# Splitting the last scaling work of the GNN front phase between ScalarE and VectorE, and issuing the first recurrent input product column block by column block

A Trainium2 kernel in raw Bass, reviewed for correctness before it was run.

## The reference

~~~python
import numpy as np
import jax
import jax.numpy as jnp
def _softmax(x, axis=-1):
    return jax.nn.softmax(x, axis=axis)
def _gelu(x):
    return jax.nn.gelu(x, approximate=True)
def _silu(x):
    return jax.nn.silu(x)
def _sigmoid(x):
    return jax.nn.sigmoid(x)
def _layernorm(x, axis=-1, eps=1e-05):
    m = jnp.mean(x, axis=axis, keepdims=True)
    v = jnp.var(x, axis=axis, keepdims=True)
    return (x - m) / jnp.sqrt(v + eps)
def _scatter_add(tgt, idx, src, axis=0):
    return tgt.at[idx].add(src)
def _segment_sum(src, seg, n):
    return jax.ops.segment_sum(src, seg, n)
kernel_name = 'mk_adj_ffn_d1_adj_r2_20ecc3'
def setup_inputs(seed: int=0):
    np.random.seed(seed)
    _w = jnp.asarray
    def _rec_inputs():
        import jax
        import jax.numpy as jnp
        _gk = jax.random.key(seed)
        x = -0.0005207 + 1.001 * jax.random.normal(jax.random.fold_in(_gk, 1), (128, 128, 128), jnp.float32)
        _w = (1.0 + jnp.arange(128, dtype=jnp.float32)) ** (-0.5)
        _w = _w / _w.mean()
        _pij = jnp.clip(0.03125 * _w[:, None] * _w[None, :], 0.0, 1.0)
        _a = jax.random.uniform(jax.random.fold_in(_gk, 2), (128, 128, 128)) < _pij
        _a = jnp.logical_or(_a, jnp.swapaxes(_a, -1, -2))
        _a = jnp.logical_or(_a, jnp.eye(128, dtype=bool))
        _af = _a.astype(jnp.float32)
        _af = _af * jax.random.uniform(jax.random.fold_in(_gk, 3), (128, 128, 128), jnp.float32, 0.05, 1)
        adj = _af
        return (x, adj)
    x, adj = _rec_inputs()
    def _L0_gnn_setup():
        import jax, jax.numpy as jnp
        import numpy as np
        EPS = 1e-07
        key = jax.random.key(seed)
        k1, k2, k3, k4, k5 = jax.random.split(key, 5)
        B, L, D, U = (8, 512, 128, 128)
        seq_data = jax.random.normal(k1, (B, L, D), dtype=jnp.float32)
        graph = jax.random.uniform(k2, (B, L, L), dtype=jnp.float32)
        scale = 1.0 / np.sqrt(D)
        e_weight = jax.random.normal(k3, (D, U), dtype=jnp.float32) * scale
        Wx = jax.random.normal(k4, (U, U), dtype=jnp.float32) * scale
        Wh = jax.random.normal(k5, (U, U), dtype=jnp.float32) * scale
        b = jnp.zeros((U,), dtype=jnp.float32)
        return {'seq_data': seq_data, 'graph': graph, 'e_weight': e_weight, 'Wx': Wx, 'Wh': Wh, 'b': b}
    _L0_gnn_all = _L0_gnn_setup()
    _L0_gnn_in = {k: v for k, v in _L0_gnn_all.items() if k in ('e_weight', 'Wx', 'Wh', 'b')}
    del _L0_gnn_all
    def _L0_ffn_setup():
        import jax, jax.numpy as jnp
        import numpy as np
        B, S, H, F, E, K = (8, 2048, 128, 256, 16, 2)
        EPS = 1e-05
        key = jax.random.key(seed)
        ks = jax.random.split(key, 9)
        sc = 0.02
        return {'x': jax.random.normal(ks[0], (B, S, H), dtype=jnp.float32), 'gate_w': jax.random.normal(ks[1], (H, E), dtype=jnp.float32) * sc, 'gate_b': jnp.zeros((E,), dtype=jnp.float32), 'w1': jax.random.normal(ks[2], (E, H, F), dtype=jnp.float32) * sc, 'b1': jnp.zeros((E, F), dtype=jnp.float32), 'w2': jax.random.normal(ks[3], (E, F, H), dtype=jnp.float32) * sc, 'b2': jnp.zeros((E, H), dtype=jnp.float32), 'gamma': jnp.ones((H,), dtype=jnp.float32), 'beta': jnp.zeros((H,), dtype=jnp.float32)}
    _L0_ffn_all = _L0_ffn_setup()
    _L0_ffn_in = {k: v for k, v in _L0_ffn_all.items() if k in ('gate_w', 'gate_b', 'w1', 'b1', 'w2', 'b2', 'gamma', 'beta')}
    del _L0_ffn_all
    return {'x': x, 'adj': adj, 'L0_gnn_e_weight': _L0_gnn_in['e_weight'], 'L0_gnn_Wx': _L0_gnn_in['Wx'], 'L0_gnn_Wh': _L0_gnn_in['Wh'], 'L0_gnn_b': _L0_gnn_in['b'], 'L0_ffn_gate_w': _L0_ffn_in['gate_w'], 'L0_ffn_gate_b': _L0_ffn_in['gate_b'], 'L0_ffn_w1': _L0_ffn_in['w1'], 'L0_ffn_b1': _L0_ffn_in['b1'], 'L0_ffn_w2': _L0_ffn_in['w2'], 'L0_ffn_b2': _L0_ffn_in['b2'], 'L0_ffn_gamma': _L0_ffn_in['gamma'], 'L0_ffn_beta': _L0_ffn_in['beta']}
def reference(x, adj, L0_gnn_e_weight, L0_gnn_Wx, L0_gnn_Wh, L0_gnn_b, L0_ffn_gate_w, L0_ffn_gate_b, L0_ffn_w1, L0_ffn_b1, L0_ffn_w2, L0_ffn_b2, L0_ffn_gamma, L0_ffn_beta):
    import jax
    import jax.numpy as jnp
    def _L0_gnn_ref(seq_data, graph, e_weight, Wx, Wh, b):
        import jax, jax.numpy as jnp
        import numpy as np
        EPS = 1e-07
        beta = jnp.einsum('bld,du->blu', seq_data, e_weight)
        norm = jnp.maximum(jnp.sum(graph, axis=2), EPS)
        beta = beta / norm[:, :, None]
        agg = jnp.einsum('blu,blm->bmu', beta, graph)
        B, L, U = agg.shape
        h0 = jnp.zeros((B, U), dtype=agg.dtype)
        def step(h, x):
            h = jnp.tanh(x @ Wx + h @ Wh + b)
            return (h, h)
        _, ys = jax.lax.scan(step, h0, jnp.swapaxes(agg, 0, 1))
        return jnp.swapaxes(ys, 0, 1)
    def _L0_ffn_ref(x, gate_w, gate_b, w1, b1, w2, b2, gamma, beta):
        import jax, jax.numpy as jnp
        import numpy as np
        B, S, H, F, E, K = (8, 2048, 128, 256, 16, 2)
        EPS = 1e-05
        gate_logits = x @ gate_w + gate_b
        topk_vals, topk_idx = jax.lax.top_k(gate_logits, K)
        topk_w = jax.nn.softmax(topk_vals, axis=-1)
        h = jax.nn.relu(jnp.einsum('bsh,ehf->bsef', x, w1) + b1)
        expert_out = jnp.einsum('bsef,efh->bseh', h, w2) + b2
        sel = jnp.take_along_axis(expert_out, topk_idx[:, :, :, None], axis=2)
        moe = jnp.sum(topk_w[..., None] * sel, axis=2)
        y = x + moe
        mu = jnp.mean(y, axis=-1, keepdims=True)
        var = jnp.var(y, axis=-1, keepdims=True)
        return (y - mu) / jnp.sqrt(var + EPS) * gamma + beta
    x = x + _L0_gnn_ref(_layernorm(x, axis=-1), adj, L0_gnn_e_weight, L0_gnn_Wx, L0_gnn_Wh, L0_gnn_b)
    x = x + _L0_ffn_ref(_layernorm(x, axis=-1), L0_ffn_gate_w, L0_ffn_gate_b, L0_ffn_w1, L0_ffn_b1, L0_ffn_w2, L0_ffn_b2, L0_ffn_gamma, L0_ffn_beta)
    return x
_drawn_inputs = setup_inputs
def setup_inputs(seed=0):
    import zlib
    import numpy as np
    out = dict(_drawn_inputs(seed))
    spreads = {'L0_gnn_b': (0.0, 0.1),
     'L0_ffn_gate_b': (0.0, 0.1),
     'L0_ffn_b1': (0.0, 0.8),
     'L0_ffn_b2': (0.0, 0.267),
     'L0_ffn_gamma': (1.0, 0.2),
     'L0_ffn_beta': (0.0, 0.1)}
    factors = {'L0_ffn_w1': 3.836, 'L0_ffn_w2': 3.031}
    for name, (base, spread) in spreads.items():
        noise = np.random.default_rng([zlib.crc32(name.encode()), seed]).standard_normal(out[name].shape)
        drawn = base * np.exp(spread * noise) if base else spread * noise
        out[name] = jnp.asarray(drawn.astype(out[name].dtype))
    for name, factor in factors.items():
        out[name] = (out[name] * factor).astype(out[name].dtype)
    return out
~~~

## The kernel before

This version passed the check below.

Parts that the change does not touch are left out, as marked.

~~~python
from contextlib import ExitStack
import concourse.bass as bass
from concourse import mybir
F32 = mybir.dt.float32
BF16 = mybir.dt.bfloat16
I32 = mybir.dt.int32
U32 = mybir.dt.uint32
ALU = mybir.AluOpType
ACT = mybir.ActivationFunctionType
AX_X = mybir.AxisListType.X
P = 128
QUAD = 4
NQ = P // QUAD
SLOTS = 8
UN = 4
PAIR = 2 * QUAD
NPAIR = NQ // 2
GNN_EPS = 1e-7
LN_EPS = 1e-5
C_MEAN, C_RSTD, C_W1, C_W2, C_TOKEN, C_POS1, C_POS2, C_SPARE = range(P, P + 8)
W_A = P + 8
C_Z, C_Y = P + 8, P + 8 + P
W_B = C_Y + P
NOWHERE = 1 << 20
ROOT_1 = (3 / 8) ** 0.2
ROOT_0 = (3 / 8 * ROOT_1) ** 0.2
ROOT_BITS = 1594523507.0
def build(nc, x, adj, eW, Wx, Wh, b, gate_w, gate_b, w1, b1, w2, b2, gamma, beta, out):
    NE, _, F = w1.shape
    NBLK = P + NE
    NQUAD = NBLK // QUAD
    RING = 12
    NIT = NBLK + 8
    NIN = NBLK + 4
    PAIRS = NE // 2
    REGION = P * P + 2 * P
    TAIL = PAIRS * REGION
    SHIFT = 4096
    ROWS = TAIL + NE * P
    with ExitStack() as ctx:
        def sb(name, shape, dt=F32):
            return ctx.enter_context(nc.sbuf_tensor(name, shape, dt))
        front = ExitStack()
        def fsb(name, shape, dt=F32):
            return front.enter_context(nc.sbuf_tensor(name, shape, dt))
        def sem(name):
            return ctx.enter_context(nc.semaphore(name))
        bank = [ctx.enter_context(nc.psum_tensor(f"bank{i}", [P, 512], F32)) for i in range(8)]
        ps_agg = bank[0:2]
        ps_rnn = bank[2:4]
        ps_ht, ps_xt, ps_lg = bank[4], bank[5], bank[6]
        ident = sb("ident", [P, P])
        mhalf = sb("mhalf", [P, 2 * QUAD])
        eps_ln = sb("eps_ln", [P, 2 * QUAD])
        posr = sb("posr", [P, 2, QUAD + 1, 2 * NE])
        base = sb("base", [P, 2 * NE])
        iota_e = sb("iota_e", [P, QUAD * 2 * NE])
        iota_b = sb("iota_b", [P, 2])
        ones = sb("ones", [P, P], BF16)
        tri = sb("tri", [P, P], BF16)
        tok = sb("tok", [P, P], I32)
        cnt = sb("cnt", [P, 2 * NE])
        cnti = sb("cnti", [P, 2 * NE], I32)
# ... lines 64 to 98 left out
        eWcT = fsb("eWcT", [P, P])
        Ec = fsb("Ec", [P, P])
        gwc = fsb("gwc", [P, NE])
        xq = fsb("xq", [P, SLOTS, QUAD * P])
        aq = fsb("aq", [P, SLOTS, QUAD * P])
        xs = fsb("xs", [P, 2, QUAD * P])
        AX = fsb("AX", [P, P, P])
        HT = fsb("HT", [P, 2, QUAD * P])
# ... lines 107 to 118 left out
        sc = fsb("sc", [P, 5, 2 * QUAD])
        scq = fsb("scq", [P, SLOTS, QUAD])
        bnb2 = fsb("bnb2", [P, 2, QUAD, 6])
        ve2 = fsb("ve2", [P, 2, PAIR])
# ... lines 123 to 131 left out
        s_const = sem("s_const")
        s_scq = sem("s_scq")
        s_prep = sem("s_prep")
        s_prepe = sem("s_prepe")
        s_bn = sem("s_bn")
        s_st = sem("s_st")
        s_pc = sem("s_pc")
        s_xs = sem("s_xs")
        s_m1 = sem("s_m1")
        s_ae = sem("s_ae")
        s_rn = sem("s_rn")
        s_th = sem("s_th")
        s_ht = sem("s_ht")
# ... lines 145 to 167 left out
        dram_a = nc.dram_tensor("rows_by_first", [ROWS, W_A], F32)
        dram_b = nc.dram_tensor("rows_by_second", [ROWS, W_B], F32)
# ... lines 170 to 172 left out
        def hold(eng, semaphore, value):
            value = value if isinstance(value, int) else eng.to_reg(value)
            eng.wait_ge(s_const, 1)
            eng.wait_ge(semaphore, value)
# ... lines 177 to 191 left out
        def scatter(dst, idx, src, n):
            return nc.gpsimd.indirect_dma_start(dst, bass.IndirectOffsetOnAxis(ap=idx, axis=0), src, None,
                                                bounds_check=limit[n], oob_is_err=False)
        def beyond(q, n):
            return not (isinstance(q, int) and q < n)
        def quads(eng, body, n=UN):
            for u in range(n):
                body(u, u)
# ... lines 200 to 203 left out
        def _(sp):
# ... lines 205 to 208 left out
            def batches(q, u):
                if beyond(q, SLOTS):
                    sp.wait_ge(s_m1, q - SLOTS + 1)
                sp.dma_start(xq[:, u, :].rearrange("p (b d) -> p b d", b=QUAD),
                             x_bt[:, bass.ds(QUAD * q, QUAD), :]).then_inc(s_ld[u], 16)
# ... lines 214 to 220 left out
            def filled(dst, w, n):
                return sp.dma_start(dst.rearrange("(i p) w -> p i w", p=P),
                                    filler[:, 0:w].rearrange("p (o w) -> p o w", o=1).broadcast_to([P, n, w]))
            quads(sp, batches, SLOTS)
            for u in range(UN):
                tiles(u, u)
# ... lines 227 to 235 left out
            for c in range(2):
                sp.dma_start(W1b[:, :, F + c], b1.rearrange("e (c f) -> c f e", c=2)[c],
                             allow_slow_non_contiguous=True).then_inc(r_w, 16)
            for dst, src in ((gm_bc, gamma), (bt_bc, beta)):
                sp.dma_start(dst[:, :], src.rearrange("(o e) -> o e", o=1).broadcast_to([P, P])).then_inc(r_w, 16)
            with sp.Fori(2, NQ // UN) as J:
                for u in range(UN):
                    tiles(UN * J + u, u)
# ... lines 244 to 246 left out
        def _(pool):
# ... lines 248 to 255 left out
            pool.wait_ge(s_pc, 2)
            g.tensor_scalar(center[:, :], ident[:, :], -1.0 / P, None, ALU.add).then_inc(s_const, 1)
            g.memset(filler[:, :], 0.0).then_inc(s_pc, 1)
            pool.wait_ge(s_pc, 3)
# ... lines 260 to 263 left out
            def scale(q, u):
# ... lines 265 to 268 left out
                g.tensor_tensor(sc[:, 1, :], mv[:, u - 1:u + 1, :, 1].rearrange("p u j -> p (u j)"), eps_ln[:, :], ALU.add)
                g.tensor_scalar(sc[:, 0, :], nrm[:, u - 1:u + 1, :].rearrange("p u j -> p (u j)"), GNN_EPS, None,
                                ALU.max).then_inc(s_pc, 1)
                pool.wait_ge(s_pc, n + 1)
                g.tensor_tensor(sc[:, 2, :], sc[:, 0, :], sc[:, 1, :], ALU.mult).then_inc(s_pc, 1)
                pool.wait_ge(s_pc, n + 2)
                g.tensor_tensor(sc[:, 3, :], sc[:, 0, :], sc[:, 2, :], ALU.mult).then_inc(s_pc, 1)
                pool.wait_ge(s_pc, n + 3)
                if beyond(q, SLOTS):
                    pool.wait_ge(s_xs, q - SLOTS + 1)
                g.tensor_tensor(scq[:, u - 1:u + 1, :].rearrange("p u j -> p (u j)"), sc[:, 3, :], mhalf[:, :],
                                ALU.pow).then_inc(s_scq, 2)
            def send(q, u):
                hold(pool, s_tok, q + 1)
                pool.wait_ge(s_w1, q // 2 + 1)
                hold(pool, s_d, q + 1)
                for j in range(QUAD):
                    scatter(dram_a.ap(), st[:, u, j, C_POS1:C_POS1 + 1].bitcast(I32), st[:, u, j, :],
                            ROWS).then_inc(s_sct[u], 16)
            quads(pool, scale, SLOTS)
            pool.wait_ge(s_row, 1)
            for n in (P * P, ROWS):
# ... lines 291 to 297 left out
            g.iota(iota_e[:, :], [[0, 2 * QUAD], [1, NE]], base=0, channel_multiplier=0,
                   allow_small_or_imprecise_dtypes=True)
            ends = posr[:, 1, QUAD, :].rearrange("p (r k o) -> p r k o", r=2, o=2)
            g.iota(ends[:, :, :, 0], [[0, 2], [REGION, PAIRS]], base=0, channel_multiplier=0,
                   allow_small_or_imprecise_dtypes=True)
            g.iota(ends[:, :, :, 1], [[0, 2], [-REGION, PAIRS]], base=1 - REGION, channel_multiplier=0,
                   allow_small_or_imprecise_dtypes=True).then_inc(r_pool, 1)
            g.iota(tok[:, :], [[1, P]], base=0, channel_multiplier=P).then_inc(r_pool, 1)
            pool.wait_ge(r_pool, 5)
            g.tensor_copy(base[:, :], posr[:, 1, QUAD, :]).then_inc(r_c, 1)
            def rest():
                g.iota(iota_b[:, :], [[P, 2]], base=0, channel_multiplier=1,
                       allow_small_or_imprecise_dtypes=True)
                g.memset(et_pe[:, :, :], 0)
                g.memset(et_act[:, :, :], 0)
# ... lines 313 to 319 left out
            rest()
            for q in range(NQ):
                send(q, q % SLOTS)
        @block.tensor
        def _(pe):
            mm = nc.tensor.matmul
            pe.wait_ge(s_w, 16 * 6)
            pe.wait_ge(s_const, 1)
            mm(bank[7][:, 0:P], eW_sb[:, :], center[:, :], start=True, stop=True).then_inc(s_prep, 1)
            pe.wait_ge(s_prepe, 1)
            mm(bank[7][:, P:2 * P], eWcT[:, :], Wx_sb[:, :], start=True, stop=True)
            mm(bank[7][:, 2 * P:2 * P + NE], center[:, :], gw_sb[:, :], start=True, stop=True).then_inc(s_prep, 1)
            pe.wait_ge(s_prepe, 2)
            def agg(q, u):
                pe.wait_ge(s_xs, q + 1)
                if beyond(q, 2):
                    pe.wait_ge(s_ae, q - 1)
                for j in range(QUAD):
                    i = mm(ps_agg[u % 2][:, j * P:(j + 1) * P], xs[:, u % 2, j * P:(j + 1) * P],
                           aq[:, u, j * P:(j + 1) * P], start=True, stop=True)
                i.then_inc(s_m1, 1)
            def turn_h(q, u):
                if beyond(q, 1):
# ... lines 343 to 353 left out
                i.then_inc(s_xt, 1)
            def logits(q, u):
                pe.wait_ge(s_xe, q + 1)
                if beyond(q, 2):
                    pe.wait_ge(s_l1, q // 2)
                for j in range(QUAD):
                    c = (u % 2 * QUAD + j) * NE
                    i = mm(ps_lg[:, c:c + NE], x1T[:, u % 2, j * P:(j + 1) * P], gwc[:, :],
                           start=True, stop=True)
                i.then_inc(s_lg, 1)
            def count(q, u):
                pe.wait_ge(s_hot, q + 1)
                if beyond(q, 2):
                    pe.wait_ge(s_pos, q - 1)
                o, w = ps_agg[u % 2], 2 * NE
                m = hot[:, u % 2, w:]
                mm(o[:, 0:5 * w], ones[:, :], hot[:, u % 2, :], start=True, stop=False, skip_group_check=True)
                mm(o[:, 0:4 * w], tri[:, :], m, start=False, stop=False, skip_group_check=True)
                for k in range(3, 0, -1):
                    i = mm(o[:, (5 - k) * w:5 * w], ones[:, :], m[:, 0:k * w], start=False, stop=k == 1,
                           skip_group_check=True)
                i.then_inc(s_cnt, 1)
            def fresh(q, u):
                return mm(ps_rnn[u % 2][:, :], Ec[:, :], AX[:, bass.ds(QUAD * q, QUAD), :], start=True, stop=True,
                          skip_group_check=True)
            def steps(q, u):
                for k in range(QUAD):
                    if k or beyond(q, 1):
                        pe.wait_ge(s_th, QUAD * q + k)
                        h = (u if k else u - 1) % 2
                        mm(ps_rnn[u % 2][:, k * P:(k + 1) * P], Wh_sb[:, :],
                           HT[:, h, ((k - 1) % QUAD) * P:((k - 1) % QUAD + 1) * P], start=False, stop=True,
                           skip_group_check=True).then_inc(s_rn, 1)
                    if k == 0 and not (isinstance(q, int) and q == NQ - 1):
                        fresh(q + 1, u + 1)
                    if k == 1 and beyond(q, 1):
                        turn_h(q - 1, u - 1)
                    if k == 1 and beyond(q, 2):
                        logits(q - 2, u - 2)
                    if k == 2 and beyond(q, 4):
                        count(q - 4, u - 4)
                    if k == 3 and beyond(q, 1):
                        turn_x(q - 1, u - 1)
            quads(pe, agg, SLOTS)
            pe.wait_ge(s_ae, NQ)
            fresh(0, 0).then_inc(s_rn, 1)
            for q in range(NQ):
                steps(q, q % SLOTS)
            pe.wait_ge(s_th, P)
            turn_h(NQ - 1, UN - 1)
            logits(NQ - 2, UN - 2)
            count(NQ - 4, UN - 4)
            turn_x(NQ - 1, SLOTS - 1)
            logits(NQ - 1, UN - 1)
            for n in range(3, 0, -1):
                count(NQ - n, UN - n)
            pe.wait_ge(coded, 1)
            for r in range(2):
                for c in range(2):
                    k = 2 * r + c
                    i = mm(bank[7][0:1, k * P:(k + 1) * P], code[:, r, c:c + 1], ident[:, :], start=True, stop=True)
            i.then_inc(coded, 1)
        @block.scalar
        def _(act):
            a = nc.scalar.activation
            act.wait_ge(s_prep, 1)
            nc.scalar.copy(eWcT[:, :], bank[7][:, 0:P]).then_inc(s_prepe, 1)
            act.wait_ge(s_prep, 2)
            nc.scalar.copy(Ec[:, :], bank[7][:, P:2 * P])
            nc.scalar.copy(gwc[:, :], bank[7][:, 2 * P:2 * P + NE]).then_inc(s_prepe, 1)
            def scaled(q, u):
                act.wait_ge(s_scq, q + 1)
                act.wait_ge(s_ld[u], 32 * (q - u) // SLOTS + 32)
                if beyond(q, 2):
                    act.wait_ge(s_m1, q - 1)
                for j in range(QUAD):
                    i = a(xs[:, u % 2, j * P:(j + 1) * P], xq[:, u, j * P:(j + 1) * P], ACT.Identity,
                          scale=scq[:, u, j:j + 1])
                i.then_inc(s_xs, 1)
            def agg_out(q, u):
                act.wait_ge(s_m1, q + 1)
                nc.scalar.copy(AX[:, :, bass.ds(QUAD * q, QUAD)],
                               ps_agg[u % 2][:, :].rearrange("p (b t) -> p t b", b=QUAD)).then_inc(s_ae, 1)
            def first(q, u):
                scaled(q, u)
                if beyond(q, 1):
                    agg_out(q - 1, u - 1)
            def x1T_out(q, u):
                act.wait_ge(s_xt, q + 1)
                if beyond(q, 2):
                    act.wait_ge(s_lg, q - 1)
                nc.scalar.copy(x1T[:, u % 2, :], ps_xt[:, :]).then_inc(s_xe, 1)
            def exps(p):
                act.wait_ge(s_dd, p + 1)
                if p > 1:
                    act.wait_ge(s_w1, p - 1)
                a(ex[:, p % 2, :], dd[:, p % 2, :], ACT.Exp).then_inc(s_ex, 1)
            def sums(p):
                act.wait_ge(s_ex, p + 1)
                a(den[:, p % 2, :], ex[:, p % 2, :], ACT.Identity, bias=unit[:, :]).then_inc(s_den, 1)
            def tokens(q, u):
                if not beyond(q, 1):
                    act.wait_ge(r_pool, 5)
                if beyond(q, SLOTS):
                    act.wait_ge(s_sct[u % SLOTS], 64 * (q - u % SLOTS) // SLOTS)
                nc.scalar.copy(st[:, u % SLOTS, :, C_TOKEN].bitcast(I32),
                               tok[:, bass.ds(QUAD * q, QUAD)]).then_inc(s_tok, 1)
            def steps(q, u):
                for k in range(QUAD):
                    if k == 0 and beyond(q, 2):
                        act.wait_ge(s_ht, q - 1)
                    act.wait_ge(s_rn, QUAD * q + k + 1)
                    a(HT[:, u % 2, k * P:(k + 1) * P], ps_rnn[u % 2][:, k * P:(k + 1) * P], ACT.Tanh,
                      bias=bcol[:, :]).then_inc(s_th, 1)
                    if k == 0 and beyond(q, 2):
                        x1T_out(q - 2, u - 2)
                    if k == 1 and q % 2 == 0 and q > 3:
                        exps(q // 2 - 2)
                        sums(q // 2 - 2)
                    if k == 0:
                        tokens(q, u)
                    if k == 2:
                        w2_mean(q)
                    if k == 3:
                        w2_centre(q)
            w2v = W2[:, :, :, :].rearrange("p e c f -> p (e c) f")
            def w2_mean(q):
                if isinstance(q, int) and q == 0:
                    act.wait_ge(r_b2, 16 * 4)
                else:
                    hold(act, w2_ok, 2 * q)
                a(w2junk[:, :], w2v[:, bass.ds(q, 1), :].rearrange("p o f -> p (o f)"), ACT.Identity, scale=-1.0 / P,
                  accum_out=w2m[:, bass.ds(q, 1)]).then_inc(w2_ok, 1)
            def w2_centre(q):
                hold(act, w2_ok, 2 * q + 1)
                w = w2v[:, bass.ds(q, 1), :].rearrange("p o f -> p (o f)")
                a(w, w, ACT.Identity, bias=w2m[:, bass.ds(q, 1)]).then_inc(w2_ok, 1)
            quads(act, first, SLOTS)
            agg_out(NQ - 1, UN - 1)
            for q in range(NQ):
                steps(q, q % SLOTS)
            x1T_out(NQ - 2, UN - 2)
            x1T_out(NQ - 1, UN - 1)
            for p in range(NPAIR - 2, NPAIR):
                exps(p)
                sums(p)
            act.wait_ge(starts, 1)
            pad(act, 8)
        @block.vector
        def _(dve):
            v = nc.vector
            def stats(q, u):
                dve.wait_ge(s_ld[u], 32 * (q - u) // SLOTS + 32)
                if beyond(q, SLOTS):
                    dve.wait_ge(s_scq, q - u % 2 - SLOTS + 2)
                for j in range(QUAD):
                    i = v.bn_stats(bnb[:, u, j, :], xq[:, u, j * P:(j + 1) * P])
                i.then_inc(s_bn, 1)
                dve.wait_ge(s_bn, q + 1)
                v.tensor_reduce(nrm[:, u, :], aq[:, u, :].rearrange("p (b d) -> p b d", b=QUAD), AX_X, ALU.add)
                for j in range(QUAD):
                    i = v.bn_aggr(mv[:, u, j, :], bnb[:, u, j, :])
                i.then_inc(s_st, 1)
            def tile_a(q, u):
                dve.wait_ge(s_ht, q + 1)
                dve.wait_ge(s_x2[u % UN], 16 * (q - u % UN) // UN + 16)
                if beyond(q, SLOTS):
                    dve.wait_ge(s_sct[u], 64 * (q - u) // SLOTS)
                v.tensor_tensor(st[:, u, :, 0:P], ps_ht[:, :].rearrange("p (i d) -> p i d", i=QUAD),
                                x2r[:, u % UN, :].rearrange("p (i d) -> p i d", i=QUAD), ALU.add).then_inc(s_x1, 1)
            def tile_b(q, u):
                dve.wait_ge(s_x1, q + 1)
                for j in range(QUAD):
                    i = v.bn_stats(bnb2[:, u % 2, j, :], st[:, u, j, 0:P])
                i.then_inc(s_b2, 1)
            def tile_b2(q, u):
                hold(dve, s_b2, q + 1)
                for j in range(QUAD):
                    i = v.bn_aggr(st[:, u, j, C_MEAN:C_RSTD + 1], bnb2[:, u % 2, j, :])
                i.then_inc(s_pr, 1)
            def two(p, c):
                s = 2 * p % SLOTS
                return st[:, s:s + 2, :, c].rearrange("p u j -> p (u j)")
            def tile_b3(p):
                dve.wait_ge(s_pr, 2 * p + 2)
                if p > 1:
                    dve.wait_ge(s_r2, p - 1)
                v.tensor_scalar(ve2[:, p % 2, :], two(p, C_RSTD), LN_EPS, None, ALU.add).then_inc(s_v2, 1)
            def root_0(p):
                dve.wait_ge(s_v2, p + 1)
                v.tensor_scalar(root_y[:, p % 2, :].bitcast(I32), ve2[:, p % 2, :].bitcast(I32), -0.5, ROOT_BITS,
                                ALU.mult, ALU.add).then_inc(s_root, 1)
            def square(n):
                def part(p):
                    h = p % 2
                    dve.wait_ge(s_root, 8 * p + 4 * n + 1)
                    v.tensor_tensor(root_a[:, h, :], root_y[:, h, :], root_y[:, h, :], ALU.mult).then_inc(s_root, 1)
                return part
            def against(n):
                def part(p):
                    h = p % 2
                    dve.wait_ge(s_root, 8 * p + 4 * n + 2)
                    v.tensor_tensor(root_b[:, h, :], root_a[:, h, :], ve2[:, h, :], ALU.mult).then_inc(s_root, 1)
                return part
            def inner(n, scale):
                def part(p):
                    h = p % 2
                    dve.wait_ge(s_root, 8 * p + 4 * n + 3)
                    v.scalar_tensor_tensor(out=root_a[:, h, :], in0=root_b[:, h, :], scalar=-10 / 3 * scale ** 2,
                                           in1=root_b[:, h, :], op0=ALU.add, op1=ALU.mult).then_inc(s_root, 1)
                return part
            def outer(n, scale):
                def part(p):
                    h = p % 2
                    dve.wait_ge(s_root, 8 * p + 4 * n + 4)
                    y = root_y[:, h, :]
                    i = v.scalar_tensor_tensor(out=two(p, C_RSTD) if n else y, in0=root_a[:, h, :],
                                               scalar=5 * scale ** 4, in1=y, op0=ALU.add, op1=ALU.mult)
                    i.then_inc(s_r2 if n else s_root, 1)
                return part
            sq_0, ag_0, in_0, ou_0 = square(0), against(0), inner(0, ROOT_0), outer(0, ROOT_0)
            sq_1, ag_1, in_1, ou_1 = square(1), against(1), inner(1, ROOT_1), outer(1, ROOT_1)
            def gate_1(p):
# ... lines 577 to 579 left out
                v.tensor_tensor(lgs[:, p % 2, :, :], ps_lg[:, 0:PAIR * NE].rearrange("p (i e) -> p i e", i=PAIR),
                                st[:, s:s + 2, :, C_RSTD:C_RSTD + 1].rearrange("p u j o -> p (u j) o")
                                .broadcast_to([P, PAIR, NE]), ALU.mult).then_inc(s_l1, 1)
            def gate_2(p):
                h = p % 2
# ... lines 585 to 606 left out
                    i = v.max_index(ix8[:, h, j, :], mx8[:, h, j, :], lgs[:, h, j, :])
                i.then_inc(s_ix, 1)
            def gate_5(q, u):
                j = q % 2 * QUAD
                dve.wait_ge(s_ix, q + 1)
                if beyond(q, 2):
                    dve.wait_ge(s_cnt, q - 1)
                v.tensor_tensor(hot[:, u % 2, 2 * NE:].rearrange("p (j r e) -> p j r e", j=QUAD, r=2),
                                ix8[:, q // 2 % 2, j:j + QUAD, 0:2].rearrange("p j (r o) -> p j r o", o=1)
                                .broadcast_to([P, QUAD, 2, NE]),
                                iota_e[:, :].rearrange("p (j r e) -> p j r e", j=QUAD, r=2),
                                ALU.is_equal).then_inc(s_hot, 1)
            def soft_2(p):
                dve.wait_ge(s_den, p + 1)
                v.reciprocal(two(p, C_W1), den[:, p % 2, :]).then_inc(s_red, 1)
            def soft_3(p):
                dve.wait_ge(s_red, p + 1)
                v.tensor_tensor(two(p, C_W2), two(p, C_W1), ex[:, p % 2, :], ALU.mult).then_inc(s_w1, 1)
            def place_1(q, u):
                h = u % 2
                dve.wait_ge(s_cnt, q + 1)
                if beyond(q, 1):
                    dve.wait_ge(s_sel, q)
                v.tensor_tensor(posr[:, h, :, :],
                                ps_agg[h][:, 0:(QUAD + 1) * 2 * NE].rearrange("p (j k) -> p j k", j=QUAD + 1),
                                posr[:, 1 - h, QUAD:QUAD + 1, :].broadcast_to([P, QUAD + 1, 2 * NE]),
                                ALU.add).then_inc(s_pos, 1)
            def place_2(q, u):
                h = u % 2
                dve.wait_ge(s_pos, q + 1)
                if beyond(q, 1):
                    dve.wait_ge(s_d, q)
                v.tensor_tensor(picked[:, :, :], posr[:, h, 0:QUAD, :].rearrange("p j (r e) -> p (j r) e", r=2),
                                hot[:, h, 2 * NE:].rearrange("p (k e) -> p k e", e=NE), ALU.mult).then_inc(s_sel, 1)
            def place_3(q, u):
                dve.wait_ge(s_sel, q + 1)
                v.tensor_reduce(st[:, u, :, C_POS1:C_POS2 + 1].bitcast(I32),
                                picked[:, :, :].rearrange("p (j r) e -> p j r e", r=2), AX_X, ALU.max,
                                apply_absolute_value=True).then_inc(s_d, 1)
            n = [0]
            def link(i):
                n[0] += 1
                i.then_inc(s_chain, 1)
                dve.wait_ge(s_chain, n[0])
            quads(dve, stats, SLOTS)
            dve.wait_ge(s_w, 16 * 6)
            dve.wait_ge(r_b2, 16 * 4)
            B = 3 * NE
            link(v.memset(b2s[:, :], 0.0))
            link(v.tensor_reduce(b2m[0:B, :], b2k[0:B, :], AX_X, ALU.add))
            link(v.tensor_scalar(b2m[0:B, :], b2m[0:B, :], -1.0 / P, None, ALU.mult))
            link(v.tensor_scalar(b2k[0:B, :], b2k[0:B, :], b2m[0:B, :], None, ALU.add))
            link(v.tensor_copy(b2hi[0:B, :], b2k[0:B, :]))
            link(v.tensor_tensor(b2k[0:B, :], b2k[0:B, :], b2hi[0:B, :], ALU.subtract))
            link(v.tensor_copy(b2mid[0:B, :], b2k[0:B, :]))
            link(v.tensor_tensor(b2k[0:B, :], b2k[0:B, :], b2mid[0:B, :], ALU.subtract))
            link(v.tensor_copy(b2lo[0:B, :], b2k[0:B, :]))
            link(v.tensor_copy(b2s[0:B, :], b2lo[0:B, :]))
            link(v.tensor_copy(b2s[0:2 * NE, :], b2mid[0:2 * NE, :]))
            link(v.tensor_copy(b2s[0:NE, :], b2hi[0:NE, :]))
            dve.wait_ge(r_c, 1)
            link(v.memset(hot[:, :, 0:2 * NE], 0.0))
            def one(part, q):
                if 0 <= q < NQ:
                    part(q, q % SLOTS)
            def pair(part, p):
                if 0 <= p < NPAIR:
                    part(p)
            def odd(t):
                p = (t - 3) // 2
                one(tile_a, t - 1)
                one(tile_b, t - 1)
                pair(gate_1, p)
                one(tile_b2, t - 1)
                pair(gate_2, p)
                one(place_1, t - 4)
                pair(gate_3, p)
                one(place_2, t - 4)
                pair(apart, p)
                one(gate_4, t - 3)
                one(place_3, t - 4)
                one(gate_5, t - 3)
            def even(t):
                p = (t - 2) // 2
                one(tile_a, t - 1)
                one(tile_b, t - 1)
                one(gate_4, t - 3)
                one(tile_b2, t - 1)
                one(gate_5, t - 3)
                pair(tile_b3, p)
                one(place_1, t - 4)
# ... lines 698 to 709 left out
                pair(ou_1, p)
            for t in range(0, NQ + 4, 2):
                even(t)
                odd(t + 1)
            dve.wait_ge(s_d, NQ)
            final = posr[:, (NQ - 1) % 2, QUAD, :]
            pads = padi[:, :].rearrange("p (k o) -> p k o", o=2)
            ends = final[0:1, :].rearrange("p (k o) -> p k o", o=2)
            v.tensor_copy(pads[:, :, 0], ends[:, :, 0])
            v.tensor_scalar(pads[:, :, 1], ends[:, :, 1], -1.0, float(1 - P), ALU.mult, ALU.add).then_inc(starts, 1)
            link(v.memset(zeros[:, :], 0.0))
            link(v.memset(stride[:, :, :, :], float(SHIFT)))
            link(v.tensor_tensor(cnt[:, :], final, base[:, :], ALU.subtract))
            link(v.tensor_scalar(cnti[:, :], cnt[:, :], float(P - 1), None, ALU.add))
            link(v.tensor_scalar(nbi[:, :], cnti[:, :], 7, None, ALU.arith_shift_right))
            link(v.tensor_copy(nb[:, :, :].rearrange("p r e -> p (r e)"), nbi[:, :]))
            for r in range(2):
                link(v.tensor_tensor_scan(iend[:, r, :], nb[:, r, :], zeros[:, :], 0.0, ALU.add, ALU.add))
            halves = nb[:, :, :].rearrange("p r (k o) -> p r k o", o=2)
            link(v.tensor_tensor(stride[:, :, :, 0], halves[:, :, :, 0], halves[:, :, :, 1], ALU.add))
            link(v.tensor_scalar(stride[:, :, :, 0], stride[:, :, :, 0], -1.0, float(REGION // P + SHIFT), ALU.mult,
                                 ALU.add))
            every = [P, 2, 2, NE]
# ... lines 733 to 735 left out
            link(v.tensor_tensor(past[:, :, :, :], past[:, :, :, :],
                                 stride[:, :, :, :].rearrange("p r (c k) o -> p r c (k o)", c=1).broadcast_to(every), ALU.mult))
            link(v.tensor_reduce(code[:, :, :], past[:, :, :, :], AX_X, ALU.add))
            v.tensor_tensor(code[:, :, :], code[:, :, :],
# ... lines 740 to 742 left out
            link(v.tensor_copy(vi[:, :, :], bank[7][0:1, :].rearrange("p (r i) -> p r i", r=2)[:, :, 0:NIN]))
            link(v.tensor_scalar(ei[:, :, :], vi[:, :, :], SHIFT.bit_length() - 1, None, ALU.arith_shift_right))
            v.tensor_scalar(si[:, :, :], vi[:, :, :], SHIFT - 1, None, ALU.bitwise_and)
            v.tensor_scalar(et_act[:, :, 0:NIN], ei[:, :, :], NE - 1, None, ALU.min)
            link(v.tensor_scalar(et_pe[:, :, 2:NIN + 2], ei[:, :, :], NE - 1, None, ALU.min))
            v.tensor_scalar(sti[:, :, :], si[:, :, :], float(P), None, ALU.mult).then_inc(tables, 1)
        front.close()
        R = sb("R", [P, RING, QUAD, W_B])
# ... lines 751 to 768 left out
        def loads_of(r, G, u):
            return 64 * (G - u) // RING + 64
        with nc.Block() as block:
            def passes(eng, body):
                for r in range(2):
                    n = NQUAD // RING
                    for u in range(RING):
                        body(r, u, u + NQUAD * r, u, False)
                    with eng.Fori(1, n - 1) as J:
                        for u in range(RING):
                            body(r, RING * J + u, RING * J + u + NQUAD * r, u, False)
# ... lines 780 to 783 left out
            def _(sp):
                def quad(r, q, G, u, last):
# ... lines 786 to 788 left out
                    for j, row in enumerate(rows):
                        if r == 0:
                            sp.dma_start(R[:, u, j, 0:W_A], dram_a.ap()[bass.ds(row, P), :]).then_inc(e_ld[u], 16)
                        else:
                            sp.dma_start(R[:, u, j, :], dram_b.ap()[bass.ds(row, P), :]).then_inc(e_ld[u], 16)
                sp.wait_ge(tables, 1)
                for u in range(SLOTS):
                    sp.wait_ge(s_sct[u], 64 * NQ // SLOTS)
                sp.wait_ge(s_fill, 32)
                sp.wait_ge(padded, 16 * NE)
                for r in range(2):
                    if r == 0:
                        for u in range(RING):
                            quad(r, u, u, u, False)
                        pad_b(sp)
                    else:
                        sp.wait_ge(padded_b, 16 * NE)
                        for u in range(RING):
                            sp.wait_ge(e_sc[u], 64 * NQUAD // RING)
                    with sp.Fori(1 - r, NQUAD // RING) as J:
                        for u in range(RING):
                            quad(r, RING * J + u, RING * J + u + NQUAD * r, u, False)
# ... lines 811 to 813 left out
            def _(pool):
                g = nc.gpsimd
                def quad(r, q, G, u, last):
                    for j in range(QUAD):
                        if r == 0:
# ... lines 819 to 822 left out
                            scatter(dram_b.ap(), R[:, u, j, C_POS2:C_POS2 + 1].bitcast(I32), R[:, u, j, :],
                                    ROWS).then_inc(e_sc[u], 16)
                        else:
                            if j == 0:
                                hold(pool, e_fin, G - NQUAD + 1)
# ... lines 828 to 831 left out
            def _(pe):
                mm = nc.tensor.matmul
                pe.wait_ge(r_w, 16 * 5)
                pe.wait_ge(r_pool, 9)
                pe.wait_ge(w2_ok, 2 * NQ)
                pe.wait_ge(tables, 1)
                def turn(r, G, u):
# ... lines 839 to 847 left out
                    i.then_inc(e_zt, 1)
                def first(G, u, h):
                    if h == 0:
                        pe.wait_ge(e_xe, G + 1)
# ... lines 852 to 948 left out
            def _(dve):
# ... lines 950 to 978 left out
                def norm_a(G, u):
# ... lines 980 to 989 left out
                    dve.wait_ge(e_ag, m + 1)
                    v.tensor_scalar(fve[:, :], fmv[:, :, 1], LN_EPS, None, ALU.add).then_inc(e_ve, 1)
                def norm_b(G, u):
                    m = G - NQUAD
                    y = R[:, u, :, C_Y:W_B]
                    v.tensor_tensor(y, y, gm_bc[:, :].rearrange("p (o d) -> p o d", o=1).broadcast_to([P, QUAD, P]),
                                    ALU.mult).then_inc(e_f1, 1)
                    dve.wait_ge(e_sd, m + 1)
                    v.reciprocal(frs[:, :], fsd[:, :]).then_inc(e_rs, 1)
# ... lines 999 to 1035 left out
_INS = ['x', 'adj', 'L0_gnn_e_weight', 'L0_gnn_Wx', 'L0_gnn_Wh', 'L0_gnn_b', 'L0_ffn_gate_w', 'L0_ffn_gate_b',
        'L0_ffn_w1', 'L0_ffn_b1', 'L0_ffn_w2', 'L0_ffn_b2', 'L0_ffn_gamma', 'L0_ffn_beta']
def kernel(**inputs):
# ... lines 1039 to 1044 left out
    for name in _INS:
        a = _np.ascontiguousarray(inputs[name])
        arrays[f"in_{name}_dram"] = a
        args.append(nc.dram_tensor(f"in_{name}_dram", a.shape, _mybir.dt.from_np(a.dtype), kind="ExternalInput").ap())
    args.append(nc.dram_tensor("out_0_dram", inputs['x'].shape, F32, kind="ExternalOutput").ap())
# ... lines 1050 to 1053 left out
~~~

## The change

The change shortens the hand-over from the aggregation phase to the recurrence. ScalarE keeps the row scaling for the first 30 quads and only evacuates PSUM for the last `LATE = 2`, whose scaling VectorE does after its statistics. The first recurrent bank is filled by four 128-column matmuls instead of one of 512 columns. The first of the four signals `s_rn`, so the first Tanh can begin while the other three are still being issued.

~~~diff
--- before.py
+++ after.py
@@ -14,8 +14,9 @@
 SLOTS = 8
 UN = 4
 PAIR = 2 * QUAD
 NPAIR = NQ // 2
+LATE = 2
 GNN_EPS = 1e-7
 LN_EPS = 1e-5
 C_MEAN, C_RSTD, C_W1, C_W2, C_TOKEN, C_POS1, C_POS2, C_SPARE = range(P, P + 8)
 W_A = P + 8
@@ -395,9 +396,13 @@
                     if k == 3 and beyond(q, 1):
                         turn_x(q - 1, u - 1)
             quads(pe, agg, SLOTS)
             pe.wait_ge(s_ae, NQ)
-            fresh(0, 0).then_inc(s_rn, 1)
+            for k in range(QUAD):
+                i = mm(ps_rnn[0][:, k * P:(k + 1) * P], Ec[:, :], AX[:, k:k + 1, :].rearrange("p o b -> p (o b)"),
+                       start=k == 0, stop=True, skip_group_check=True)
+                if k == 0:
+                    i.then_inc(s_rn, 1)
             for q in range(NQ):
                 steps(q, q % SLOTS)
             pe.wait_ge(s_th, P)
             turn_h(NQ - 1, UN - 1)
@@ -437,8 +442,19 @@
             def first(q, u):
                 scaled(q, u)
                 if beyond(q, 1):
                     agg_out(q - 1, u - 1)
+            def rounds(n):
+                for u in range(n):
+                    first(u, u)
+                with act.Fori(1, NQ // n - 1) as J:
+                    for u in range(n):
+                        first(n * J + u, u)
+                for q in range(NQ - n, NQ):
+                    if q < NQ - LATE:
+                        first(q, q % n)
+                    else:
+                        agg_out(q - 1, q - 1)
             def x1T_out(q, u):
                 act.wait_ge(s_xt, q + 1)
                 if beyond(q, 2):
                     act.wait_ge(s_lg, q - 1)
@@ -487,9 +503,9 @@
             def w2_centre(q):
                 hold(act, w2_ok, 2 * q + 1)
                 w = w2v[:, bass.ds(q, 1), :].rearrange("p o f -> p (o f)")
                 a(w, w, ACT.Identity, bias=w2m[:, bass.ds(q, 1)]).then_inc(w2_ok, 1)
-            quads(act, first, SLOTS)
+            rounds(SLOTS)
             agg_out(NQ - 1, UN - 1)
             for q in range(NQ):
                 steps(q, q % SLOTS)
             x1T_out(NQ - 2, UN - 2)
@@ -648,8 +664,15 @@
                 n[0] += 1
                 i.then_inc(s_chain, 1)
                 dve.wait_ge(s_chain, n[0])
             quads(dve, stats, SLOTS)
+            for q in range(NQ - LATE, NQ):
+                dve.wait_ge(s_scq, q + 1)
+                dve.wait_ge(s_m1, q - 1)
+                for j in range(QUAD):
+                    i = v.tensor_scalar(xs[:, q % 2, j * P:(j + 1) * P], xq[:, q % SLOTS, j * P:(j + 1) * P],
+                                        scq[:, q % SLOTS, j:j + 1], None, ALU.mult)
+                i.then_inc(s_xs, 1)
             dve.wait_ge(s_w, 16 * 6)
             dve.wait_ge(r_b2, 16 * 4)
             B = 3 * NE
             link(v.memset(b2s[:, :], 0.0))
~~~

## The check

The check is the build for the chip, then a run in the instruction-level simulator with its race detector on. The run must end, and the outputs must be finite and agree with the reference within bounds. The ways it can end:

A. it passes
B. a data race: two accesses to the same memory (SBUF, PSUM or DRAM) that nothing orders, a PSUM bank conflict among them
C. a semaphore race: a wait that different increments can meet, or an increment or clear that is not ordered with a wait and can change what the wait sees
D. deadlock or hang: instructions wait on each other for ever, whether the build finds the cycle, the simulator stops, or the run times out
E. NaN or inf turns up in an output or on the way
F. wrong values: finite, but they differ from the reference by more than the check allows
G. a read of memory that was never written or still holds another tile's data, or an access out of bounds
H. the build refuses the kernel: no space, an operand or instruction that the hardware rules do not allow, or a check of the builder such as low-precision accumulation
I. the chip stops the program with an error

## The review, before the run

**Trip counts on ScalarE.** `rounds(8)` runs `first` for q = 0..7, then `Fori(1, 3)` covers q = 8..23, then the tail covers 24..29. At q = 30 and 31 only `agg_out(29, 29)` and `agg_out(30, 30)` run, and the existing `agg_out(NQ - 1, UN - 1)` closes. Each quad is evacuated once, with the right bank parity (29→1, 30→0, 3→1). `s_ae` still reaches 32. Safe.

**Inputs of the VectorE scaling.** The `xq` loads for q = 30 and 31 were already awaited by `stats` on the same engine. `scq` is covered by `dve.wait_ge(s_scq, q + 1)`; GpSimd adds 2 per pair, so the total is 32. Slots 6 and 7 are not reloaded afterwards. Safe.

**Reuse of `xs`.** Before quad 30, `dve.wait_ge(s_m1, q - 1)` asks for 29, so agg(28) has finished reading half 0. Before quad 31 it asks for 30, so agg(29) should have finished with half 1. This matches the old ScalarE wait, provided that agg(29) itself started correctly.

**Who increments `s_xs`.** This place deserves the least trust. Previously ScalarE alone incremented it, in quad order. Now ScalarE gives counts for q = 0..29 and VectorE for 30 and 31. TensorE consumes it by value: `pe.wait_ge(s_xs, q + 1)`.

- For agg(29) TensorE waits for 30, meant to be ScalarE's thirtieth increment.
- VectorE's quad 30 needs `s_scq >= 31` and `s_m1 >= 29`. The latter means agg(28) is done, which implies only 29 ScalarE increments.
- ScalarE's `scaled(29)` needs `s_m1 >= 28`, so it may still be running. In program order it follows `agg_out(27)`.
- The visible GpSimd wait on `s_xs` for the last pair asks for 31 - 8 + 1 = 24, so it orders nothing here.

Twenty-nine ScalarE increments plus VectorE's first make 30. TensorE's wait can therefore be met without quad 29, and agg(29) would read `xs[:, 1]` while ScalarE writes it. The timing is close. After the increment for q = 28, ScalarE has a 512-column evacuation (about 0.6 µs) and four 128-column activations (about 1.2 µs). TensorE needs roughly 0.9 µs for agg(28), then VectorE roughly 0.5 µs. Even if ScalarE wins in one run, no line orders VectorE's increment after the wait for 30. A `dve.wait_ge(s_xs, q)` or a separate semaphore would order it.

**First recurrent bank.** `AX[:, k:k + 1, :]` flattens to the right [P, P] block. `start=k == 0` clears the bank's written bits once, and the next three matmuls overwrite clear columns, so the values are right. The later `start=False` accumulation follows in TensorE program order.

The increment now sits on the first of the four matmuls. ScalarE may read `ps_rnn[0][:, 0:P]` while TensorE writes columns 128..511 of the same bank and quadrants. The Trainium skill's PSUM page says that a matmul write and a ScalarE read on one bank and quadrant collide even at disjoint columns. Every other PSUM hand-over visible in this phase keeps a bank exclusive. This is a second, later suspect; its class would be a bank conflict.

**Deadlock.** VectorE's new waits depend on TensorE aggregations up to 29, which need ScalarE quads and earlier statistics. No cycle.

**Build and numerics.** `tensor_scalar` with a [P, 1] fp32 scalar is ordinary, and the product equals the Identity activation with scale. No uninitialised reads found.

The `s_xs` fault comes earlier in execution than the bank overlap, and it is a wait that different increments can meet. If the detector sees it only through `xs`, or reports only the bank, the class becomes a data race.

Chances: A 7%, B 32%, C 54%, D 2%, E 1%, F 2%, G 1%, H 1%, I 0%.

Forecast: C

## The result

The version failed with a semaphore race.

~~~text
SemaphoreRace: DVE (I-3233) increments semaphore 120:s_xs from 30 to 31 and is not ordered after PE (I-887)'s wait for it >= 30, which can be met by Activation (I-2247) (incremented it to 30) and also by this update: on hardware the wait may pass after either.
~~~

## The repair

A later version passed the same check. Against the failing version:

~~~diff
--- before.py
+++ after.py
@@ -132,18 +132,19 @@
         s_w = sem("s_w")
         s_const = sem("s_const")
         s_scq = sem("s_scq")
         s_prep = sem("s_prep")
         s_prepe = sem("s_prepe")
         s_bn = sem("s_bn")
         s_st = sem("s_st")
         s_pc = sem("s_pc")
         s_xs = sem("s_xs")
+        s_xl = sem("s_xl")
         s_m1 = sem("s_m1")
         s_ae = sem("s_ae")
         s_rn = sem("s_rn")
         s_th = sem("s_th")
         s_ht = sem("s_ht")
         s_x1 = sem("s_x1")
         s_b2 = sem("s_b2")
         s_v2 = sem("s_v2")
         s_pr = sem("s_pr")
@@ -325,20 +326,23 @@
         def _(pe):
             mm = nc.tensor.matmul
             pe.wait_ge(s_w, 16 * 6)
             pe.wait_ge(s_const, 1)
             mm(bank[7][:, 0:P], eW_sb[:, :], center[:, :], start=True, stop=True).then_inc(s_prep, 1)
             pe.wait_ge(s_prepe, 1)
             mm(bank[7][:, P:2 * P], eWcT[:, :], Wx_sb[:, :], start=True, stop=True)
             mm(bank[7][:, 2 * P:2 * P + NE], center[:, :], gw_sb[:, :], start=True, stop=True).then_inc(s_prep, 1)
             pe.wait_ge(s_prepe, 2)
-            def agg(q, u):
-                pe.wait_ge(s_xs, q + 1)
+            def agg(q, u, late=False):
+                if late:
+                    pe.wait_ge(s_xl, q + LATE - NQ + 1)
+                else:
+                    pe.wait_ge(s_xs, q + 1)
                 if beyond(q, 2):
                     pe.wait_ge(s_ae, q - 1)
                 for j in range(QUAD):
                     i = mm(ps_agg[u % 2][:, j * P:(j + 1) * P], xs[:, u % 2, j * P:(j + 1) * P],
                            aq[:, u, j * P:(j + 1) * P], start=True, stop=True)
                 i.then_inc(s_m1, 1)
             def turn_h(q, u):
                 if beyond(q, 1):
                     pe.wait_ge(s_x1, q)
@@ -389,25 +393,29 @@
                         fresh(q + 1, u + 1)
                     if k == 1 and beyond(q, 1):
                         turn_h(q - 1, u - 1)
                     if k == 1 and beyond(q, 2):
                         logits(q - 2, u - 2)
                     if k == 2 and beyond(q, 4):
                         count(q - 4, u - 4)
                     if k == 3 and beyond(q, 1):
                         turn_x(q - 1, u - 1)
-            quads(pe, agg, SLOTS)
+            for u in range(SLOTS):
+                agg(u, u)
+            with pe.Fori(1, NQ // SLOTS - 1) as J:
+                for u in range(SLOTS):
+                    agg(SLOTS * J + u, u)
+            for q in range(NQ - SLOTS, NQ):
+                agg(q, q % SLOTS, q >= NQ - LATE)
             pe.wait_ge(s_ae, NQ)
-            for k in range(QUAD):
-                i = mm(ps_rnn[0][:, k * P:(k + 1) * P], Ec[:, :], AX[:, k:k + 1, :].rearrange("p o b -> p (o b)"),
-                       start=k == 0, stop=True, skip_group_check=True)
-                if k == 0:
-                    i.then_inc(s_rn, 1)
+            mm(ps_xt[:, 0:P], Ec[:, :], AX[:, 0:1, :].rearrange("p o b -> p (o b)"), start=True,
+               stop=True).then_inc(s_rn, 1)
+            mm(ps_rnn[0][:, P:QUAD * P], Ec[:, :], AX[:, 1:QUAD, :], start=True, stop=True, skip_group_check=True)
             for q in range(NQ):
                 steps(q, q % SLOTS)
             pe.wait_ge(s_th, P)
             turn_h(NQ - 1, UN - 1)
             logits(NQ - 2, UN - 2)
             count(NQ - 4, UN - 4)
             turn_x(NQ - 1, SLOTS - 1)
             logits(NQ - 1, UN - 1)
             for n in range(3, 0, -1):
@@ -473,20 +481,20 @@
                 if beyond(q, SLOTS):
                     act.wait_ge(s_sct[u % SLOTS], 64 * (q - u % SLOTS) // SLOTS)
                 nc.scalar.copy(st[:, u % SLOTS, :, C_TOKEN].bitcast(I32),
                                tok[:, bass.ds(QUAD * q, QUAD)]).then_inc(s_tok, 1)
             def steps(q, u):
                 for k in range(QUAD):
                     if k == 0 and beyond(q, 2):
                         act.wait_ge(s_ht, q - 1)
                     act.wait_ge(s_rn, QUAD * q + k + 1)
-                    a(HT[:, u % 2, k * P:(k + 1) * P], ps_rnn[u % 2][:, k * P:(k + 1) * P], ACT.Tanh,
-                      bias=bcol[:, :]).then_inc(s_th, 1)
+                    z = ps_rnn[u % 2][:, k * P:(k + 1) * P] if q or k else ps_xt[:, 0:P]
+                    a(HT[:, u % 2, k * P:(k + 1) * P], z, ACT.Tanh, bias=bcol[:, :]).then_inc(s_th, 1)
                     if k == 0 and beyond(q, 2):
                         x1T_out(q - 2, u - 2)
                     if k == 1 and q % 2 == 0 and q > 3:
                         exps(q // 2 - 2)
                         sums(q // 2 - 2)
                     if k == 0:
                         tokens(q, u)
                     if k == 2:
                         w2_mean(q)
@@ -665,19 +673,19 @@
                 i.then_inc(s_chain, 1)
                 dve.wait_ge(s_chain, n[0])
             quads(dve, stats, SLOTS)
             for q in range(NQ - LATE, NQ):
                 dve.wait_ge(s_scq, q + 1)
                 dve.wait_ge(s_m1, q - 1)
                 for j in range(QUAD):
                     i = v.tensor_scalar(xs[:, q % 2, j * P:(j + 1) * P], xq[:, q % SLOTS, j * P:(j + 1) * P],
                                         scq[:, q % SLOTS, j:j + 1], None, ALU.mult)
-                i.then_inc(s_xs, 1)
+                i.then_inc(s_xl, 1)
             dve.wait_ge(s_w, 16 * 6)
             dve.wait_ge(r_b2, 16 * 4)
             B = 3 * NE
             link(v.memset(b2s[:, :], 0.0))
             link(v.tensor_reduce(b2m[0:B, :], b2k[0:B, :], AX_X, ALU.add))
             link(v.tensor_scalar(b2m[0:B, :], b2m[0:B, :], -1.0 / P, None, ALU.mult))
             link(v.tensor_scalar(b2k[0:B, :], b2k[0:B, :], b2m[0:B, :], None, ALU.add))
             link(v.tensor_copy(b2hi[0:B, :], b2k[0:B, :]))
             link(v.tensor_tensor(b2k[0:B, :], b2k[0:B, :], b2hi[0:B, :], ALU.subtract))
~~~

## Which parts matter

Each of these was run through the same check:

- only the part of the repair at lines 141 to 141 (from `s_m1 = sem("s_m1")`) of the failing version: failed with a semaphore race, as before
- only the part of the repair at lines 482 to 483 (from `a(HT[:, u % 2, k * P:(k + 1) * P], ps_rnn[u % 2][:, k * P:(k + 1) * P]`) of the failing version: failed with a semaphore race, as before
- the repair without its part at lines 398 to 404 (from `quads(pe, agg, SLOTS)`) of the failing version: deadlocked ("DeadlockException: Deadlock detected! / simulate(): machine quiescent with 14 timeline(s) still parked — deadlock: /   core 0 I-194: parked on SemWait { wait: SyncWait { sync_type: semaphore, id: 127, ant_name: Some("s_x1"), wait_mode: sem_ge_imm, wait_value: Some(1), wait_reg: None }, receive_overhead_ns: 0 }")
- the repair without its part at lines 482 to 483 (from `a(HT[:, u % 2, k * P:(k + 1) * P], ps_rnn[u % 2][:, k * P:(k + 1) * P]`) of the failing version: read memory that it had not written, or went out of bounds ("RuntimeError: Attempt to read data for psum tensor bank2 (id: 3) accessed memory that's uninitialized")
- the repair without its part at lines 674 to 674 (from `i.then_inc(s_xs, 1)`) of the failing version: failed with a semaphore race, as before

## Why

**The fault.** `s_xs` gained a second producer. ScalarE increments it for quads 0 to 29, and VectorE's late loop ends with `i.then_inc(s_xs, 1)` for quads 30 and 31. TensorE consumes it by count, in `pe.wait_ge(s_xs, q + 1)`. Nothing orders VectorE's first increment after ScalarE's thirtieth.

**The arithmetic.**
- The wait for 30 in the message belongs to agg(29), because q + 1 = 30.
- VectorE's first late trip has q = 30. It needs `dve.wait_ge(s_scq, q + 1)`, which is 31, and `dve.wait_ge(s_m1, q - 1)`, which is 29.
- A count of 29 in `s_m1` means agg(28) is complete. That implies 29 ScalarE increments, not 30.
- ScalarE's `scaled(29)` needs only `s_m1` at 28, so it may still be writing `xs[:, 1]`.

Twenty-nine ScalarE increments plus one from VectorE also make 30, so agg(29) could start before quad 29 is scaled. In the simulated run ScalarE came first: it took the count to 30 and VectorE took it from 30 to 31. The detector objects because nothing orders VectorE's increment after TensorE's wait, which either update can meet.

**What cures it.** Three edits act together.
- `s_xl = sem("s_xl")` gives VectorE its own semaphore.
- The late loop now does `i.then_inc(s_xl, 1)`.
- `agg` takes `late`, and its last two quads wait on `pe.wait_ge(s_xl, q + LATE - NQ + 1)`, that is 1 and 2. The loop is written out so that the tail has integer `q` for the test `q >= NQ - LATE`.

After that `s_xs` has ScalarE as its only producer and ends at 30, so the wait for 30 can be met only when quad 29 is ready. This orders the data and does not merely silence the check.

**What the part runs decide.**
- Declaring the semaphore alone still races.
- The repair with VectorE still on `s_xs` still races, so that increment is essential.
- The repair without the part at 398 to 404, which also brings back the old four matmuls, deadlocks. In code order, TensorE's agg(30) still waits for `s_xs` at 31, while VectorE's late loop, written later in the file, now increments `s_xl`. So `s_xs` stops at 30 and TensorE waits for ever. ScalarE's agg_out(30) then waits for `s_m1` at 31. The printed `s_x1` wait is one of 14 parked timelines. The code makes it a downstream victim, since the printed code increments `s_x1` in `tile_a`, after a wait for `s_ht`.

**What is separate.** The edits that send the first column block of the first recurrent product to `ps_xt` and let the first Tanh read `z` from there do not touch `s_xs`. The Tanh edit alone still races. Without it the repair reads uninitialised `bank2`, because that first block now lands in `ps_xt` while Tanh still reads `ps_rnn[0]`. Those two edits therefore form a pair.

They address another hazard. In the failing version the first of four matmuls signals `s_rn`, and the other three go on writing the bank that Tanh reads. No run keeps the old four matmuls with the semaphore cured, so whether the check would have reported a bank conflict next is not run. A repair with only the `s_xl` edits is likewise not run.

## On a chip

It could do harm: if VectorE's increment lands before ScalarE's thirtieth, TensorE may multiply a half-written or stale `xs[:, 1]`, and quad 29 can come out wrong. This rests on the code's wait values and on the tool's statement that "on hardware the wait may pass after either". How often that order would occur is not shown.

## The review in hindsight

The review was right on cause and letter. The deciding step was to turn VectorE's `s_m1` wait into a count of the other producer's increments: "The latter means agg(28) is done, which implies only 29 ScalarE increments." Adding VectorE's one gave 30, exactly the value agg(29) waits for.

It also allowed for the order that the run then showed: "Even if ScalarE wins in one run, no line orders VectorE's increment after the wait for 30."

One claim went further than its support. It offered "A `dve.wait_ge(s_xs, q)` or a separate semaphore" as equal remedies. The first would put VectorE's increment after ScalarE's thirtieth, which protects the data. It would not put it after TensorE's wait, which is what the message names. Whether the detector accepts that is not run; only a repair with the separate semaphore, which also moves the first column block, was shown to pass.

The suspicion about the first recurrent bank was reasonable and the repair moves that product's first column block to another bank, but no run isolates it.

## What to carry to other kernels

When part of a loop moves to another engine, check whether both engines now increment one counting semaphore. For each wait, count the increments that the new producer may add while the old one is still short: if the sum reaches the wait value, the wait no longer names its data. Here a semaphore for each producer removed the race once producer and consumer both moved: with TensorE's loop left as it was the repair deadlocked, and with VectorE's increment left as it was it still raced. Check every other wait on the old semaphore as well.
